# A change to a kernel

A Trainium2 kernel in raw Bass. Each change is traced through the code before it is run; then its result is given, and at the end why.

## The inputs

From the reference program:

~~~python
kernel_name = 'mk_cond_seq_d4_seqx_r4_8f9353'
~~~

The reference program's inputs, by name, type and shape:

~~~text
x: float32 [8, 512, 256]
cond_2048: float32 [8, 512]
itok_S_0_1023: int32 [512]
mask_BxSx1_fk1: float32 [8, 512, 1]
mask_BxS_ff1: float32 [8, 512]
L0_cond_ln_w: float32 [256]
L0_cond_ln_b: float32 [256]
L0_cond_Wq: float32 [256, 256]
L0_cond_bq: float32 [256]
L0_cond_Wk: float32 [256, 256]
L0_cond_bk: float32 [256]
L0_cond_Wv: float32 [256, 256]
L0_cond_bv: float32 [256]
L0_cond_W_emb: float32 [512, 512]
L0_cond_b_emb: float32 [512]
L0_cond_ln2_w: float32 [256]
L0_cond_ln2_b: float32 [256]
L0_cond_W_out: float32 [256, 256]
L0_cond_b_out: float32 [256]
L1_cond_ln_g: float32 [256]
L1_cond_ln_b: float32 [256]
L1_cond_ada_w: float32 [768, 512]
L1_cond_ada_b: float32 [768]
L1_cond_in_proj_w: float32 [1024, 256]
L1_cond_conv_w: float32 [512, 4]
L1_cond_conv_b: float32 [512]
L1_cond_x_proj_w: float32 [96, 512]
L1_cond_dt_proj_w: float32 [512, 64]
L1_cond_dt_proj_b: float32 [512]
L1_cond_A_log: float32 [512, 16]
L1_cond_D_param: float32 [512]
L1_cond_out_proj_w: float32 [256, 512]
L2_cond_norm_w: float32 [256]
L2_cond_norm_b: float32 [256]
L2_cond_q_w: float32 [256, 256]
L2_cond_q_b: float32 [256]
L2_cond_k_w: float32 [256, 256]
L2_cond_k_b: float32 [256]
L2_cond_v_w: float32 [256, 256]
L2_cond_v_b: float32 [256]
L2_cond_emb_w: float32 [512, 512]
L2_cond_emb_b: float32 [512]
L2_cond_sb_norm_w: float32 [256]
L2_cond_sb_norm_b: float32 [256]
L2_cond_out_w: float32 [256, 256]
L2_cond_out_b: float32 [256]
L3_cond_W_ada: float32 [512, 768]
L3_cond_b_ada: float32 [768]
L3_cond_gamma: float32 [256]
L3_cond_beta: float32 [256]
L3_cond_W_in: float32 [256, 1024]
L3_cond_conv_w: float32 [512, 1, 4]
L3_cond_conv_b: float32 [512]
L3_cond_W_xp: float32 [512, 96]
L3_cond_W_dt: float32 [64, 512]
L3_cond_b_dt: float32 [512]
L3_cond_A_log: float32 [512, 16]
L3_cond_D_param: float32 [512]
L3_cond_W_out: float32 [512, 256]
~~~

## The kernel

This version passes the check below. Parts that the changes do not touch are left out, as marked.

~~~python
from contextlib import ExitStack
import numpy as np
import concourse.bass as bass
from concourse import mybir
F32 = mybir.dt.float32
I32 = mybir.dt.int32
BF16 = mybir.dt.bfloat16
ALU = mybir.AluOpType
ACT = mybir.ActivationFunctionType
AX = mybir.AxisListType
P = 128
B, T, D = 8, 512, 256
# ... lines 13 to 69 left out
def linear_attention(nc, io, keep):
    with ExitStack() as ctx:
# ... lines 72 to 139 left out
        with nc.Block("layer0") as block:
# ... lines 141 to 179 left out
            def _(pool):
                pool.sem_inc(res_free, 2)
# ... lines 182 to 196 left out
                with pool.Fori(0, B // 2) as pair:
                    for p in range(2):
# ... lines 199 to 202 left out
                        pool.sem_inc(res_free, 1)
            @block.vector
            def _(dve):
                dve.sem_inc(res_ok, 2)
# ... lines 207 to 242 left out
                def layer_norm(b, p, loads):
# ... lines 244 to 248 left out
                    dve.sem_inc(passed_v, 1)
# ... lines 250 to 257 left out
                def layer_norm2(b):
# ... lines 259 to 263 left out
                    dve.sem_inc(passed_v, 1)
# ... lines 265 to 277 left out
                def body(b, p, has_prev, has_next, loads):
# ... lines 279 to 304 left out
                    if has_next:
# ... lines 306 to 327 left out
            def _(act):
# ... lines 329 to 347 left out
                def body(b, p, has_prev, has_next):
# ... lines 349 to 369 left out
                    if has_next:
# ... lines 371 to 383 left out
                    if not has_next:
# ... lines 385 to 392 left out
            def _(pe):
# ... lines 394 to 435 left out
                def body(b, p, has_prev, has_next):
# ... lines 437 to 476 left out
                    if not has_next:
# ... lines 478 to 517 left out
def mamba(nc, io, keep, layer, src, dst, gathered):
# ... lines 519 to 521 left out
    with ExitStack() as ctx:
# ... lines 523 to 596 left out
        passed_v, passed_p = sem("passed_v"), sem("passed_p")
        with nc.Block(f"layer{layer}") as block:
            @block.sync
            def _(sp):
# ... lines 601 to 649 left out
                sp.sem_inc(stored, 16)
                sp.sem_inc(y_st, 16)
# ... lines 652 to 771 left out
            def _(dve):
                dve.memset(conv_in[:, :, 0:TAPS - 1], 0.0).then_inc(pad_ok, 1)
                dve.sem_inc(scan_ok, CREDIT)
# ... lines 775 to 781 left out
                def ln_stats(b):
# ... lines 783 to 786 left out
                    dve.sem_inc(passed_v, 1)
# ... lines 788 to 855 left out
            def _(pool):
                pool.sem_inc(hc_ok, CREDIT)
                pool.sem_inc(res_ok, CREDIT)
                if gathered:
                    pool.wait_ge(idx_ld, 32)
                def next_rows(b):
                    pool.wait_ge(xn_tr, b * DH)
                    pool.sem_inc(passed_p, 1)
                    pool.tensor_scalar(idx_x[:], idx_x[:], float(T), None, ALU.add).then_inc(idx_ok, 1)
                def gather_x(b, t):
                    if t == 0 and not first(b):
                        pool.wait_ge(idx_ok, b)
                        pool.sem_inc(passed_p, 1)
# ... lines 869 to 872 left out
                def skip_term(b, j):
                    pool.wait_ge(xd_mm, b + 1)
                    pool.wait_ge(du_ok, b * JB + j + 1)
                    pool.sem_inc(passed_p, 1)
# ... lines 877 to 882 left out
                def gather_y(b, p, t):
                    if t == 0:
                        pool.wait_ge(y_st, b * OUT_PARTS * 16 + OUT_PARTS * 16 + 16)
                        pool.wait_ge(res_ok, b * OUT_PARTS + CREDIT)
                        pool.sem_inc(passed_p, 1)
# ... lines 888 to 931 left out
            def _(pe):
                pe.sem_inc(dbu_ok, CREDIT)
                pe.sem_inc(sum_ok, H_RING)
                pe.sem_inc(out_mm, 1)
# ... lines 936 to 1086 left out
GROUPS = 4
GH = H2 // GROUPS
GU = 2 * TB
V_COLS = P // GH
# ... lines 1091 to 1093 left out
MASK_AT = len(Q_PARTS) * W2
MAX_AT = MASK_AT + 3
STACK = MAX_AT + 3
HALF_USES = PAIRS * TB // 2
HEAD_USES = 2 * PAIRS * TB
def softmax_attention(nc, io, keep):
    with ExitStack() as ctx:
# ... lines 1101 to 1105 left out
        w = sb("w", [P, DH, 4 * D])
        wq, wk, wv, wo = (w[:, :, i * D:(i + 1) * D] for i in range(4))
        mask_t = sb("mask_t", [P, B, TB])
        mask_parts = sb("mask_parts", [B, 3, T], BF16)
        x_in = sb("x_in", [P, TB, D])
        xnT = sb("xnT", [P, DH, T])
        stats, moments, rstd = sb("stats", [P, TB, 6]), sb("moments", [P, TB, 2]), sb("rstd", [P, TB])
        stats2, moments2, rstd2 = sb("stats2", [P, TB, 6]), sb("moments2", [P, TB, 2]), sb("rstd2", [P, TB])
        parts = sb("parts", [P, 2, 3, DH, T], BF16)
        rest = sb("rest", [P, DH, T])
        qs, ks = sb("qs", [STACK, 2, H2, T], BF16), sb("ks", [STACK, 2, H2, T], BF16)
        v = sb("v", [P, 2, TB, H2, V_COLS])
        q_max = sb("q_max", [P, GROUPS, GH, TB])
        m_parts = sb("m_parts", [GH * TB, GROUPS, 3, P], BF16)
        m_rest = sb("m_rest", [GH * TB, P])
        probs = sb("probs", [P, GH, 2, TB, T])
        mask_all, mask_add = probs[0:B, 0, 0, 0, :], probs[0:B, 0, 0, 1, :]
        rows, row_rest = probs[0:1, 0, 0, 2, :], probs[0:1, 0, 0, 3, :]
        yT = sb("yT", [P, T])
        inv_sum = sb("inv_sum", [P, TB, GH])
        y = sb("y", [P, TB, D])
        hT = sb("hT", [P, DH, T])
        res = sb("res", [P, TB, D])
        ring = ctx.enter_context(nc.psum_tensor("l2_ring", [P, RING, T], F32))
        ps_y = ctx.enter_context(nc.psum_tensor("l2_ps_y", [P, T], F32))
        ps_x, ps_s, ps_o = (ctx.enter_context(nc.psum_tensor("l2_" + name, [P, T], F32)) for name in ("ps_x", "ps_s", "ps_o"))
        halves = (ps_o, ps_x)
        rows_ld, split_ok, row_stack_ld, ones_ok = sem("rows_ld"), sem("split"), sem("row_stack_ld"), sem("ones")
        w_ld, fill_ok, mask_ok, mask_p1, mask_p2, mask_p3, mask_st = (
            sem("w_ld"), sem("fill"), sem("mask"), sem("mask_p1"), sem("mask_p2"), sem("mask_p3"), sem("mask_st"))
        x_ld, mom_ok, rstd_ok, xn_ok, xn_tr, xnT_ok = sem("x_ld"), sem("mom"), sem("rstd"), sem("xn"), sem("xn_tr"), sem("xnT")
        qk_mm, p1_ok, rest_ok, p2_ok, p3_ok, parts_st, stack_ld = (
            sem("qk_mm"), sem("p1"), sem("rest"), sem("p2"), sem("p3"), sem("parts_st"), sem("stack_ld"))
        v_mm, v_ok = sem("v_mm"), sem("v")
        s_mm, smax_ok, m_tr, m1_ok, mr_ok, m2p_ok, m3_ok, exp_mm, exp_ok, pv_ok, yt_ok, y_tr, y_ok, inv_ok = (
            sem("s_mm"), sem("smax"), sem("m_tr"), sem("m1"), sem("mr"), sem("m2p"), sem("m3"), sem("exp_mm"), sem("exp"), sem("pv"),
            sem("yt"), sem("y_tr"), sem("y"), sem("inv"))
        m_ld = [sem(f"m_ld{g}") for g in range(GROUPS)]
        st2_ok, mom2_ok, rstd2_ok, yn_ok, yn_tr, hT_ok, o_mm, res_ld, res_ok, stored = (
            sem("st2"), sem("mom2"), sem("rstd2"), sem("yn"), sem("yn_tr"), sem("hT"), sem("o_mm"), sem("res_ld"), sem("res"), sem("stored"))
        st_ok, ln_a, ln_b, passed, passed_p = sem("st"), sem("ln_a"), sem("ln_b"), sem("passed"), sem("passed_p")
        OUT = TB // 2
        def bias_pair(name):
            r = ROWS.index(name) - ROWS.index("L2_bv")
            return row_stack[:, r * D:(r + 1) * D].unsqueeze(1).to_broadcast([3, 2, D])
        def rows_of(ap, b):
            return ap[bass.ds(b * T, T), :].rearrange("(k p) d -> p k d", p=P)
        y_tok = ps_s[:].rearrange("p (t h c) -> p t h c", h=GH, c=V_COLS)
        def first(b):
            return isinstance(b, int) and b == 0
        def early(b):
            return isinstance(b, int) and b < 2
        def batches(body):
            def one(eng):
                body(0, 0, False, True, True)
                with eng.Fori(0, 2) as two:
                    body(two * 2 + 1, 1, True, True, True)
                    body(two * 2 + 2, 0, True, True, True)
                body(B - 3, (B - 3) % 2, True, True, True)
                body(B - 2, (B - 2) % 2, True, True, False)
                body(B - 1, (B - 1) % 2, True, False, False)
            return one
        with nc.Block("layer2") as block:
            @block.sync
            def _(sp):
                sp.sem_inc(stored, 16)
                def load_x(b):
                    if not first(b):
                        sp.wait_ge(xn_tr, b * DH)
                    sp.dma_start(x_in[:], rows_of(io["x2"], b)).then_inc(x_ld, 16)
                def parts_out(b, p):
                    sp.wait_ge(p3_ok, b * 2 * DH + 2 * DH)
                    for i in range(2):
                        for a in range(3):
                            sp.dma_start(io["parts"][p, i, a, :, :].rearrange("(g p) t -> p g t", p=P), parts[:, i, a, :, :]).then_inc(parts_st, 16)
                def stack(b, p):
                    sp.wait_ge(parts_st, b * 96 + 96)
                    if not early(b):
                        sp.wait_ge(exp_ok, (b - 1) * HEAD_USES + RING)
                    for i, (dst, order) in enumerate(((qs, Q_PARTS), (ks, K_PARTS))):
# ... lines 1186 to 1196 stand in the diff
                def out(b):
                    sp.wait_ge(res_ok, b * OUT + OUT)
                    sp.dma_start(rows_of(io["x3"], b), res[:]).then_inc(stored, 16)
                @batches
# ... lines 1201 to 1217 stand in the diff
                sp.dma_start(w[:], io["L2_w"]).then_inc(w_ld, 16)
                sp.dma_start(mask_t[:], io["mask2_t"]).then_inc(w_ld, 16)
                sp.dma_start(mask_all, io["mask2_k"]).then_inc(w_ld, 16)
                sp.dma_start(rows, io["rows"][:, 4 * D:6 * D]).then_inc(rows_ld, 16)
                sp.wait_ge(split_ok, 4)
                for a in range(3):
                    sp.dma_start(row_stack[a:a + 1, :], row_parts[:, a, :]).then_inc(row_stack_ld, 16)
                sp.wait_ge(mask_p3, 1)
                sp.dma_start(io["mask_parts"], mask_parts[:]).then_inc(mask_st, 16)
                sp.wait_ge(mask_st, 16)
                parts_out(0, 0)
                load_x(1)
                sp.wait_ge(fill_ok, 4)
# ... lines 1231 to 1237 stand in the diff
                sp.wait_ge(stored, 16 * B + 16)
            @block.gpsimd
            def _(pool):
                pool.memset(ones_b[:], 1.0).then_inc(ones_ok, 1)
                pool.memset(qs[MASK_AT:STACK, :, :, :], 1.0).then_inc(fill_ok, 1)
                pool.wait_ge(fill_ok, 1)
                pool.memset(ks[MASK_AT:STACK, :, :, :], -1.0).then_inc(fill_ok, 1)
                for p in range(2):
                    pool.wait_ge(fill_ok, 2 + p)
                    pool.memset(v[:, p, :, :, W2:V_COLS], 1.0).then_inc(fill_ok, 1)
                def rest_parts(b, i, g):
                    n = b * 2 * DH + i * DH + g + 1
                    pool.wait_ge(rest_ok, n)
                    pool.sem_inc(passed_p, 1)
                    pool.tensor_copy(parts[:, i, 1, g, :], rest[:, g, :]).then_inc(p2_ok, 1)
# ... lines 1253 to 1259 stand in the diff
                    pool.tensor_copy(m_parts[:, g, 1, :], m_rest[:]).then_inc(m2p_ok, 1)
# ... lines 1261 to 1277 stand in the diff
                for b in range(2):
# ... lines 1279 to 1285 stand in the diff
                dve.sem_inc(smax_ok, RING)
                def ln_stats(b, t2):
                    if t2 == 0:
                        dve.wait_ge(x_ld, b * 16 + 16)
                    for t in (2 * t2, 2 * t2 + 1):
                        last = dve.bn_stats(stats[:, t, :], x_in[:, t, :])
                    if t2:
                        last.then_inc(st_ok, 1)
                def ln_moments(b):
                    dve.wait_ge(st_ok, b + 1)
                    dve.sem_inc(passed, 1)
                    for t in range(TB):
                        last = dve.bn_aggr(moments[:, t, :], stats[:, t, :])
                    last.then_inc(mom_ok, 1)
                def ln_apply(b, t2):
                    if t2 == 0:
                        dve.wait_ge(rstd_ok, b + 1)
                    for t in (2 * t2, 2 * t2 + 1):
                        last = dve.tensor_scalar(x_in[:, t, :], x_in[:, t, :], moments[:, t, 0:1], rstd[:, t:t + 1], ALU.subtract, ALU.mult)
                    if t2:
                        last.then_inc(xn_ok, 1)
                def split(b, i, g):
                    n = b * 2 * DH + i * DH + g + 1
                    bias = vec(vecs, "L2_q_bias" if i == 0 else "L2_k_bias")[:, g:g + 1]
                    dve.wait_ge(p1_ok, n)
                    if not (first(b) and i == 0):
                        dve.wait_ge(p3_ok, n - DH)
                    dve.scalar_tensor_tensor(rest[:, g, :], halves[g][:], bias, parts[:, i, 0, g, :], ALU.add, ALU.subtract).then_inc(rest_ok, 1)
                def max_parts(b, g):
                    n = b * GROUPS + g + 1
                    dve.wait_ge(m_tr, n)
                    if not first(b):
                        dve.wait_ge(m_ld[g], b * 48)
                    ps = ps_s[0:GH * TB, 0:P]
                    dve.tensor_copy(m_parts[:, g, 0, :], ps).then_inc(m1_ok, 1)
                    dve.wait_ge(m1_ok, n)
                    if not (first(b) and g == 0):
                        dve.wait_ge(m3_ok, n - 1)
                    dve.tensor_tensor(m_rest[:], ps, m_parts[:, g, 0, :], ALU.subtract).then_inc(mr_ok, 1)
                def maximum(b, u, half, slot):
                    pair, t = u // TB, u % TB
                    dve.wait_ge(s_mm, b * HEAD_USES + 2 * u + half + 1)
                    if u % (2 * TB) == 0 and half == 0 and not first(b):
                        dve.wait_ge(m_tr, (b - 1) * GROUPS + pair // 2 + 1)
                    i = 2 * (pair % 2) + half
                    dve.tensor_reduce(q_max[:, pair // 2, i, t:t + 1], ring[:, slot, :], AX.X, ALU.max).then_inc(smax_ok, 1)
                def quotient(b, p, g):
                    n = b * GROUPS + g + 1
                    dve.wait_ge(y_tr, n)
                    if g == 0 and not first(b):
                        dve.wait_ge(yn_tr, b * DH)
                    dve.reciprocal(inv_sum[:], y_tok[:, :, :, W2]).then_inc(inv_ok, 1)
                    dve.wait_ge(inv_ok, n)
                    dve.tensor_tensor(y[:, :, g * GH * W2:(g + 1) * GH * W2].rearrange("p t (h c) -> p t h c", c=W2), y_tok[:, :, :, 0:W2],
                                      inv_sum[:].unsqueeze(3).to_broadcast([P, TB, GH, W2]), ALU.mult).then_inc(y_ok, 1)
                def ln2_stats(b, t2):
                    if t2 == 0:
                        dve.wait_ge(y_ok, b * GROUPS + GROUPS)
                    for t in (2 * t2, 2 * t2 + 1):
                        last = dve.bn_stats(stats2[:, t, :], y[:, t, :])
                    if t2:
                        last.then_inc(st2_ok, 1)
                def ln2_moments(b):
                    dve.wait_ge(st2_ok, b + 1)
                    dve.sem_inc(passed, 1)
                    for t in range(TB):
                        last = dve.bn_aggr(moments2[:, t, :], stats2[:, t, :])
                    last.then_inc(mom2_ok, 1)
                def ln2_apply(b, t2):
                    if t2 == 0:
                        dve.wait_ge(rstd2_ok, b + 1)
                    for t in (2 * t2, 2 * t2 + 1):
                        last = dve.tensor_scalar(y[:, t, :], y[:, t, :], moments2[:, t, 0:1], rstd2[:, t:t + 1], ALU.subtract, ALU.mult)
                    if t2:
                        last.then_inc(yn_ok, 1)
                def result(b, t):
                    dve.wait_ge(o_mm, b * OUT + t + 1)
                    dve.wait_ge(res_ld, b * 16 + 16)
                    dve.tensor_tensor(res[:, 2 * t:2 * t + 2, :], halves[t][:].rearrange("p (k d) -> p k d", d=D), res[:, 2 * t:2 * t + 2, :], ALU.add).then_inc(res_ok, 1)
                @batches
                def run(b, p, has_post, has_next, has_after):
                    n = 0
                    for i in range(2 * HALF_USES):
                        for half in range(2):
# ... lines 1370 to 1373 left out
                            elif has_next:
# ... lines 1375 to 1382 left out
                            if has_post:
                                if s == 15: quotient(b - 1, 1 - p, GROUPS - 1)
# ... lines 1385 to 1392 left out
                            if has_next and s == 51: max_parts(b + 1, 0)
# ... lines 1394 to 1435 left out
                quotient(B - 1, (B - 1) % 2, GROUPS - 1)
# ... lines 1437 to 1444 left out
            def _(act):
                act.preload_act_table_set(EXP_LN)
                act.sem_inc(exp_ok, RING)
# ... lines 1448 to 1461 left out
                def v_part(b, p, h):
                    act.wait_ge(v_mm, b * OUT + h + 1)
                    if h == 0 and not early(b):
                        act.wait_ge(pv_ok, (b - 1) * GROUPS)
# ... lines 1466 to 1475 left out
                def products_out(b, g):
                    n = b * GROUPS + g
# ... lines 1478 to 1482 left out
                def run(b, p, has_post, has_next, has_after):
                    n = 0
                    for i in range(2 * HALF_USES):
                        pair, t = i // TB, i % TB
                        for half in range(2):
                            act.wait_ge(exp_mm, b * HEAD_USES + 2 * i + half + 1)
                            if i % GU == 0 and half == 0 and not (first(b) and i < 2 * GU):
                                act.wait_ge(pv_ok, b * GROUPS + i // GU - 1)
                            act.activation(probs[:, pair % GH, half, t, :], ring[:, n % RING, :], ACT.Exp).then_inc(exp_ok, 1)
                            n += 2 if i < HALF_USES or has_next else 1
                            s = 2 * i + half
                            if has_after and s == 5: ln_rstd(b + 2, moments, mom_ok, rstd, ln_a, rstd_ok)
                            if has_post and s == 11: products_out(b - 1, GROUPS - 1)
                            if has_next and s in (12, 15): v_part(b + 1, 1 - p, (s - 12) // 3)
# ... lines 1497 to 1522 left out
                products_out(B - 1, GROUPS - 1)
# ... lines 1524 to 1527 left out
            def _(pe):
# ... lines 1529 to 1564 left out
                def max_rows(b, g):
                    pe.wait_ge(smax_ok, b * HEAD_USES + (g + 1) * 4 * TB + RING)
                    take(ps_s, mr_ok, b * GROUPS + g + 1)
                    pe.transpose(ps_s[0:GH * TB, 0:P], q_max[:, g, :, :].rearrange("p h t -> p (h t)"), ident[:]).then_inc(m_tr, 1)
# ... lines 1569 to 1582 left out
                def times_v(b, p, g, m):
                    if m == 0:
                        pe.wait_ge(exp_ok, b * HEAD_USES + (g + 1) * 2 * GU + RING)
                        pe.wait_ge(v_ok, b * OUT + OUT)
                        if not (first(b) and g == 0):
                            pe.wait_ge(yt_ok, b * GROUPS + g)
                    for i in range(GH):
                        last = pe.matmul(ps_y[i * V_COLS:(i + 1) * V_COLS, :], v[:, p, m, g * GH + i, :], probs[:, (2 * g + i // 2) % GH, i % 2, m, :],
# ... lines 1591 to 1593 left out
                def turn(b, g):
                    pe.wait_ge(yt_ok, b * GROUPS + g + 1)
                    take(ps_s, y_ok, b * GROUPS + g + 1)
# ... lines 1597 to 1599 left out
                def max_scores(b, p, u, half, slot):
# ... lines 1601 to 1604 left out
                    pe.matmul(ring[:, slot, :], qs[0:MAX_AT, p, hd, t * P:(t + 1) * P], ks[0:MAX_AT, p, hd, :], start=True, stop=True).then_inc(s_mm, 1)
                def exp_scores(b, p, u, half, slot):
                    pair, t = u // TB, u % TB
                    if u % (2 * TB) == 0 and half == 0:
                        pe.wait_ge(m_ld[pair // 2], b * 48 + 48)
                    hd = 2 * pair + half
                    pe.matmul(ring[:, slot, :], ks[:, p, hd, t * P:(t + 1) * P], qs[:, p, hd, :], start=True, stop=True).then_inc(exp_mm, 1)
                @batches
                def run(b, p, has_post, has_next, has_after):
# ... lines 1614 to 1623 left out
                    if not first(b):
                        reader[ps_s.name] = (y_ok, b * GROUPS - 1)
                        if has_next:
                            reader[ps_o.name] = (rest_ok, b * 2 * DH + 4 * DH - 1)
                            reader[ps_x.name] = (rest_ok, b * 2 * DH + 4 * DH)
                    for i in range(2 * HALF_USES):
                        for half in range(2):
# ... lines 1631 to 1633 left out
                            if i < HALF_USES or has_next:
# ... lines 1635 to 1640 left out
                            if has_next and s in (0, 2, 12, 14): v_rows(b + 1, (0, 2, 12, 14).index(s))
                            if has_post and s in (4, 6, 8, 10): times_v(b - 1, 1 - p, GROUPS - 1, (s - 4) // 2)
                            if has_post and s == 13: turn(b - 1, GROUPS - 1)
# ... lines 1644 to 1652 left out
                            if has_next and s == 49: max_rows(b + 1, 0)
# ... lines 1654 to 1678 left out
                for m in range(TB):
                    times_v(B - 1, (B - 1) % 2, GROUPS - 1, m)
                turn(B - 1, GROUPS - 1)
# ... lines 1682 to 1775 left out
~~~

## The check

Each version is built for the chip and then run in the instruction-level simulator with its race detector on. The run must end, and the outputs must be finite and agree with the reference within bounds. A version can fail by a data race, a semaphore race, a deadlock, NaN or inf, wrong values, a read of memory that it has not written, or a refusal by the build. The simulator fills memory that was never written with NaN and refuses most reads of bytes that still belong to an earlier tile.

## Change 1, to the kernel above

~~~diff
--- before.py
+++ after.py
@@ -1186,11 +1186,6 @@
                         for s, a in enumerate(order):
                             sp.dma_start(dst[s * W2:(s + 1) * W2, p, :, :], io["parts"][p, i, a, :, :].rearrange("(h c) t -> c h t", c=W2)).then_inc(stack_ld, 16)
                     sp.dma_start(ks[MASK_AT:MASK_AT + 3, p, :, :], io["mask_parts"][bass.ds(b, 1), :, :].rearrange("b a t -> a b t").to_broadcast([3, H2, T])).then_inc(stack_ld, 16)
-                def max_out(b, p, g):
-                    sp.wait_ge(m3_ok, b * GROUPS + g + 1)
-                    for a in range(3):
-                        sp.dma_start(qs[MAX_AT + a:MAX_AT + a + 1, p, g * GH:(g + 1) * GH, :].rearrange("o h (t n) -> o (h t) n", n=P),
-                                     m_parts[:, g, a, :]).then_inc(m_ld[g], 16)
                 def res_load(b):
                     sp.wait_ge(stored, b * 16 + 16)
                     sp.dma_start(res[:], rows_of(io["x2"], b)).then_inc(res_ld, 16)
@@ -1201,17 +1196,13 @@
                 def run(b, p, has_post, has_next, has_after):
                     if has_post:
                         res_load(b - 1)
-                    max_out(b, p, 1)
                     if has_next:
+                        sp.wait_ge(m3_ok, b * GROUPS + 2)
                         stack(b + 1, 1 - p)
-                    max_out(b, p, 2)
                     if has_after and not (isinstance(b, int) and b == B - 3):
                         load_x(b + 3)
                     if has_post:
                         out(b - 1)
-                    max_out(b, p, 3)
-                    if has_next:
-                        max_out(b + 1, 1 - p, 0)
                     if has_after:
                         parts_out(b + 2, p)
                 load_x(0)
@@ -1231,7 +1222,6 @@
                 stack(0, 0)
                 parts_out(1, 1)
                 load_x(2)
-                max_out(0, 0, 0)
                 run(sp)
                 res_load(B - 1)
                 out(B - 1)
@@ -1253,7 +1243,7 @@
                     pool.wait_ge(p2_ok, n)
                     pool.sem_inc(passed_p, 1)
                     pool.tensor_tensor(parts[:, i, 2, g, :], rest[:, g, :], parts[:, i, 1, g, :], ALU.subtract).then_inc(p3_ok, 1)
-                def max_rest(b, g):
+                def max_rest(b, p, g):
                     n = b * GROUPS + g + 1
                     pool.wait_ge(mr_ok, n)
                     pool.sem_inc(passed_p, 1)
@@ -1261,17 +1251,22 @@
                     pool.wait_ge(m2p_ok, n)
                     pool.sem_inc(passed_p, 1)
                     pool.tensor_tensor(m_parts[:, g, 2, :], m_rest[:], m_parts[:, g, 1, :], ALU.subtract).then_inc(m3_ok, 1)
+                    pool.wait_ge(m3_ok, n)
+                    pool.sem_inc(passed_p, 1)
+                    for a in range(3):
+                        pool.dma_start(qs[MAX_AT + a:MAX_AT + a + 1, p, g * GH:(g + 1) * GH, :].rearrange("o h (t n) -> o (h t) n", n=P),
+                                       m_parts[:, g, a, :]).then_inc(m_ld[g], 16)
                 @batches
                 def run(b, p, has_post, has_next, has_after):
-                    max_rest(b, 1)
-                    max_rest(b, 2)
+                    max_rest(b, p, 1)
+                    max_rest(b, p, 2)
                     if has_after:
                         rest_parts(b + 2, 0, 0)
-                    max_rest(b, 3)
+                    max_rest(b, p, 3)
                     if has_after:
                         rest_parts(b + 2, 0, 1)
                     if has_next:
-                        max_rest(b + 1, 0)
+                        max_rest(b + 1, 1 - p, 0)
                     if has_after:
                         rest_parts(b + 2, 1, 0)
                         rest_parts(b + 2, 1, 1)
@@ -1279,7 +1274,7 @@
                     for i in range(2):
                         for g in range(DH):
                             rest_parts(b, i, g)
-                max_rest(0, 0)
+                max_rest(0, 0, 0)
                 run(pool)
             @block.vector
             def _(dve):
~~~

### Trace

1. The hunks in order.
 - sync: `max_out` goes. It held a wait on `m3_ok` and three DMAs per group from `m_parts[:, g, a, :]` to the `qs` rows `MAX_AT+a`, adding 48 to `m_ld[g]`.
 - sync `run`: four `max_out` calls go, and `sp.wait_ge(m3_ok, b * GROUPS + 2)` stands before `stack(b + 1, 1 - p)`.
 - sync prologue: `max_out(0, 0, 0)` goes.
 - gpsimd: `max_rest` takes `p`, then waits `m3_ok >= n`, increments `passed_p`, and issues the same three DMAs.
 - gpsimd `run` and prologue: parities are passed as `p`, `1 - p` and `0`.

2. Operands and coverage. `GH*TB = 16` when T=512 gives TB=4 and GH=4. The source is [16,128] BF16 and the destination is one partition of 16x128 BF16. Nothing is cast and no PSUM is touched, so a GpSimd-issued DMA is legal, and the shape expressions are unchanged. Old coverage was group 0 of batch 0 in the prologue, groups 1 to 3 of b in `run(b)`, and group 0 of b+1 under `has_next`. The new calls give the same set. Parity: `run(0,0)` writes (0,0,1..3) and (1,1,0); `run(7,1)` writes groups 1..3 with p=1 and nothing for batch 8. In the Fori body `p` is a Python 0 or 1, so addresses stay static.

3. Are the three sources complete when the DMAs are issued? Slot 0 is DVE's copy with `.then_inc(m1_ok, 1)`, waited by DVE before the subtract that raises `mr_ok`. Pool waits `mr_ok`. Slot 1 raises `m2p_ok`, waited. Slot 2 raises `m3_ok`, and the new `pool.wait_ge(m3_ok, n)` waits for it. That wait is needed, since queue order on Pool says nothing about completion for a DMA. For b=0, g=0, n=1; for b=3, g=2, n=15; for b=7, g=3, n=32. Each equals the number of `m3_ok` increments at that point, as `run` takes the groups in order.

4. Could `m_parts[:, g]` be overwritten while the DMA reads it? The next writer is `max_parts(b+1, g)`, with `dve.wait_ge(m_ld[g], b * 48)` in its own batch numbering. Batch 1 needs 48, all three DMAs of batch 0. Pool's writes of slots 1 and 2 follow `mr_ok`, which follows that wait. `m_rest` is not read by the DMAs.

5. Initial fill of `qs`. Sync used to issue the first `max_out` after `sp.wait_ge(fill_ok, 4)`, and Pool has no such wait. `pool.memset(qs[MASK_AT:STACK, ...])` raises `fill_ok` to 1, and Pool itself runs `pool.wait_ge(fill_ok, 1)` before the ks memset. The memset covers both parities and has landed before any Pool DMA. PE's sight of the fills still comes by way of sync's `fill_ok` 4 wait and the stack.

6. Does the DMA overwrite `qs` rows that PE still reads for the batch two before? Sync formerly ran `stack(b, p)` first, which waits `exp_ok >= (b-1)*HEAD_USES + RING`. Pool does not wait for `exp_ok`. For b=2, p=0, g=0 the readers are `exp_scores` of batch 0. Pool's DMA needs `mr_ok >= 9`, DVE needs `m_tr >= 9`, and that is raised by PE's `max_rows(2, 0)`, traced at s == 49 of `run(1)`, after every batch-0 exp matmul in PE's stream. The Trainium skill's TensorE page states that matmuls start and complete in program order, and a transpose is such a matmul. There is also a semaphore path: in `run(1)` PE's exp matmuls reuse the ring slots of batch 0's exp matmuls, each behind a wait on `exp_ok`. Groups 1 to 3 come later still.

7. Overlap with `stack`. Its q rows end at `len(Q_PARTS) * W2 = MASK_AT`, and its mask rows are in `ks`. The Pool DMAs write `qs` partitions MAX_AT to MAX_AT+2. `max_scores` reads `qs[0:MAX_AT]`. All are disjoint, so DMAs from two queues may run together.

8. Count races on `m_ld[g]`. PE waits `b * 48 + 48`. Could batch b+1 add to it before PE's wait for b? Take group 0: the increments of b+1 need `max_rows(b+1, 0)`, at s == 49 of `run(b)`, while PE's wait for pair 0 is at the start of that run's exp stream. For groups 1 to 3 the b+1 rows lie in the next run. DVE's wait for `b*48` is upstream of the increments of b. Every increment now comes from one issuer, and each wait is for the full count.

9. Removed sync waits, first `m3_ok >= b*4+2`. It is kept by the new line, so `stack(b+1)` cannot begin raising `stack_ld` earlier than before. `stack` itself waits `parts_st`, and `exp_ok` when not early.

10. The wait for `b*4+3` preceded `load_x(b+3)`. That load has `sp.wait_ge(xn_tr, b * DH)`; for b+3 = 3 this means all transposes of batches 0 to 2 out of `x_in`. DVE's `x_ld` wait for batch 2 precedes those transposes.

11. The wait for `b*4+4` and that for `(b+1)*4+1` preceded `parts_out(b+2, p)`. This writes DRAM `io["parts"][p]`, which `stack(b, p)` reads by DMA, and the Trainium skill's DMA page says the same queue does not order them. Does some wait still stand between? `parts_out(2, 0)` waits `p3_ok >= 12`. The twelfth increment is `rest_parts(2, 1, 1)`, which Pool traces after `max_rest(1, 1, 0)`. Pool had therefore waited `mr_ok >= 5`, reached through the batch-0 and batch-1 max scores, so PE had consumed the batch-0 stack. PE's `stack_ld` wait stands in omitted lines. The old ordering rested on this same chain via `m3_ok` 5, and the new one carries it via `p3_ok`.

12. `out(b-1)` waits `res_ok` and `res_load` waits `stored`, so both stand on their own.

13. Deadlock. Pool's new wait is on its own preceding instruction, and the issues do not wait for PE. Sync waits less than before: in `run(0)` it needs `m3_ok >= 2`, from Pool's `max_rest(0, 0, 1)`, which needs no `stack(1)` data. The prologue `parts_out(1, 1)` needs `p3_ok` 8, which Pool supplies before `max_rest(0, 0, 0)`. At the end PE's last `m_ld[3] >= 384` matches 8 batches of 48, so no DMA is left unobserved.

14. Weighing. Every removed wait is either restored or covered. The riskiest new access is Pool's write to `qs[MAX_AT...]` without the `exp_ok` wait, closed by `pool.wait_ge(mr_ok, n)` behind PE's in-order `m_tr`. Next is the `io["parts"]` rewrite, closed by `p3_ok` behind `max_rest(b + 1, 1 - p, 0)`. What doubt remains lies in the omitted PE waits. The forecast is a pass.

Verdict before the run: it passes the check (chance of passing: 86 in 100).

### Result

The version passed the check. It also gave the right result on a Trainium2 chip.

## Why change 1 passed

A near version failed with a semaphore race:

~~~text
SemaphoreRace: SP (I-12775) increments semaphore 249:l2_stack_ld from 208 to 224 and is not ordered after PE (I-16798)'s wait for it >= 208, which can be met by SP (I-12764) (incremented it to 208) and also by this update: on hardware the wait may pass after either.
~~~

From that version to this one:

~~~diff
--- before.py
+++ after.py
@@ -1198,4 +1198,5 @@
                         res_load(b - 1)
                     if has_next:
+                        sp.wait_ge(m3_ok, b * GROUPS + 2)
                         stack(b + 1, 1 - p)
                     if has_after and not (isinstance(b, int) and b == B - 3):
~~~

The weakest place is `stack_ld`. All stack DMAs of all batches add 16 to this one semaphore, and removing `max_out(b, p, 1)` from sync also removed its wait on `m3_ok` ahead of `stack(b + 1, 1 - p)`. The new line `sp.wait_ge(m3_ok, b * GROUPS + 2)` restores it.

In `run(0)` it asks for 2. The second `m3_ok` increment follows Pool's `mr_ok` wait, then DVE's `dve.wait_ge(m_tr, n)`, then PE's `max_rows(0, 1)`. That transpose needs batch 0's max scores, which read the stacked `qs` and `ks`; PE's wait on `stack_ld` for them is in left-out lines. So SP cannot raise the count for batch 1 before PE has passed the wait for batch 0.

The near version differs by that one line, and its message shows the loss: SP takes `l2_stack_ld` "from 208 to 224", unordered after PE's wait for 208. The 208 is 13 DMAs of 16, likely the end of `stack(0, 0)`; the 224 is the first DMA of `stack(1, 1)`. Batch 1 is `early`, so `stack` adds no `exp_ok` wait there.

The rule comes from the message, and the Trainium skill's DMA page supports it: with two DMAs in flight on one semaphore, later completions can fill an earlier count.

The trace in hindsight. The forecast was right. Step 9 decided it: the new line keeps `stack(b+1)` from raising `stack_ld` early. It did so by likeness to the old wait and did not write out the chain from `m3_ok` back through `mr_ok` and `m_tr` to PE; step 11 used such a chain for the DRAM buffer. Step 14 ranked the `qs` write as riskiest, while the near version's failure lies on `stack_ld`. Steps 8 and 11 lean on left-out PE lines, as does the ring path in step 6; the pass and the right result on the chip agree with them but do not show those lines.

To carry over. When DMAs move to another queue together with their waits, check for each wait removed which later DMAs on the old queue it held back, above all those that add to a semaphore shared by successive batches and still awaited for the earlier one.
